# Start-up rework: more adjacency chunks loaded in pieces, quarter-size products for the first five halves, bias spread by a matmul, and batch 0's split shared out in two steps

A Trainium2 kernel in raw Bass, reviewed for correctness before it was run.

## The reference

~~~python
import numpy as np
import jax
import jax.numpy as jnp
def _softmax(x, axis=-1):
    return jax.nn.softmax(x, axis=axis)
def _gelu(x):
    return jax.nn.gelu(x, approximate=True)
def _silu(x):
    return jax.nn.silu(x)
def _sigmoid(x):
    return jax.nn.sigmoid(x)
def _layernorm(x, axis=-1, eps=1e-05):
    m = jnp.mean(x, axis=axis, keepdims=True)
    v = jnp.var(x, axis=axis, keepdims=True)
    return (x - m) / jnp.sqrt(v + eps)
def _scatter_add(tgt, idx, src, axis=0):
    return tgt.at[idx].add(src)
def _segment_sum(src, seg, n):
    return jax.ops.segment_sum(src, seg, n)
kernel_name = 'mk_adj_resnorm_d1_adj_r2_f619af'
def setup_inputs(seed: int=0):
    np.random.seed(seed)
    _w = jnp.asarray
    def _rec_inputs():
        import jax
        import jax.numpy as jnp
        _gk = jax.random.key(seed)
        x = -0.0002928 + 1 * jax.random.normal(jax.random.fold_in(_gk, 1), (8, 1024, 128), jnp.float32)
        _w = (1.0 + jnp.arange(1024, dtype=jnp.float32)) ** (-0.5)
        _w = _w / _w.mean()
        _pij = jnp.clip(0.015625 * _w[:, None] * _w[None, :], 0.0, 1.0)
        _a = jax.random.uniform(jax.random.fold_in(_gk, 2), (8, 1024, 1024)) < _pij
        adj = _a.astype(jnp.int32)
        return (x, adj)
    x, adj = _rec_inputs()
    def _L0_gnn_setup():
        import jax, jax.numpy as jnp
        import numpy as np
        B, N, D_IN, D_OUT, R = (8, 1024, 128, 128, 4)
        key = jax.random.key(seed)
        k1, k2, k3, k4 = jax.random.split(key, 4)
        x = jax.random.normal(k1, (B, N, D_IN), dtype=jnp.float32)
        adj = jnp.zeros((1,), dtype=jnp.float32)
        relation = jax.random.randint(k2, (B, N, N), 0, R + 1, dtype=jnp.int32)
        weight = jax.random.normal(k3, (R, D_IN, D_OUT), dtype=jnp.float32) * 0.05
        bias = jax.random.normal(k4, (D_OUT,), dtype=jnp.float32) * 0.05
        return {'x': x, 'adj': adj, 'relation': relation, 'weight': weight, 'bias': bias}
    _L0_gnn_all = _L0_gnn_setup()
    _L0_gnn_in = {k: v for k, v in _L0_gnn_all.items() if k in ('adj', 'weight', 'bias')}
    del _L0_gnn_all
    return {'x': x, 'adj': adj, 'L0_gnn_adj': _L0_gnn_in['adj'], 'L0_gnn_weight': _L0_gnn_in['weight'], 'L0_gnn_bias': _L0_gnn_in['bias']}
def reference(x, adj, L0_gnn_adj, L0_gnn_weight, L0_gnn_bias):
    import jax
    import jax.numpy as jnp
    def _L0_gnn_ref(x, adj, relation, weight, bias):
        import jax, jax.numpy as jnp
        import numpy as np
        B, N, D_IN, D_OUT, R = (8, 1024, 128, 128, 4)
        rel_ids = jnp.arange(1, weight.shape[0] + 1, dtype=relation.dtype)
        masks = (relation[None] == rel_ids[:, None, None, None]).astype(x.dtype)
        h = jnp.einsum('rbnm,bmd->rbnd', masks, x)
        y = jnp.einsum('rbnd,rdo->bno', h, weight)
        return y + bias
    x = _layernorm(x + _L0_gnn_ref(x, L0_gnn_adj, adj, L0_gnn_weight, L0_gnn_bias), axis=-1)
    return x
_drawn_inputs = setup_inputs
def setup_inputs(seed=0):
    import zlib
    import numpy as np
    out = dict(_drawn_inputs(seed))
    spreads = {}
    factors = {}
    for name, (base, spread) in spreads.items():
        noise = np.random.default_rng([zlib.crc32(name.encode()), seed]).standard_normal(out[name].shape)
        drawn = base * np.exp(spread * noise) if base else spread * noise
        out[name] = jnp.asarray(drawn.astype(out[name].dtype))
    for name, factor in factors.items():
        out[name] = (out[name] * factor).astype(out[name].dtype)
    return out
~~~

## The kernel before

This version passed the check below.

~~~python
import concourse.bass as bass
from concourse import mybir
from contextlib import ExitStack
WORD = 4
CH = 4
PARTS = 3
ONE_BITS = 0x38
OTHER_BITS = 0xFFFFFFFF ^ (ONE_BITS * 0x01010101)
def relational_layer(nc, x, adj, weight, bias, out):
    fp32, bf16, fp8 = mybir.dt.float32, mybir.dt.bfloat16, mybir.dt.float8e4
    i32, u32 = mybir.dt.int32, mybir.dt.uint32
    ALU, ACT, AX = mybir.AluOpType, mybir.ActivationFunctionType, mybir.AxisListType
    B, N, D = x.shape
    R = weight.shape[0]
    P = 128
    TILES = N // P
    J = N // (WORD * P)
    O = TILES // CH
    HT = 2 * O
    UNITS = CH * B
    HALVES = 2 * B
    NADJ = 8
    NX = 5
    NMASK = 4
    NMT = 6
    NTOTAL = 3
    NBANK = 3
    NTP = 3
    PIECED = 2
    NY = 2
    BANK = 512
    EPS = 1e-5
    LAST = B - 1
    x_p = x.rearrange("b (p t) d -> b p (t d)", p=P)
    out_p = out.rearrange("b (p t) d -> b p (t d)", p=P)
    adj_p = adj.rearrange("b (p c o) m -> b c p (o m)", p=P, c=CH)
    ctx = ExitStack()
    with ctx:
        def sb(name, shape, dt):
            return ctx.enter_context(nc.sbuf_tensor(name, shape, dt))
        def pb(name, shape, dt):
            return ctx.enter_context(nc.psum_tensor(name, shape, dt))
        def sem(name):
            return ctx.enter_context(nc.semaphore(name))
        adj_sb = sb("adj_sb", [P, NADJ, O * N], i32)
        mask = sb("mask", [P, NMASK, O * N], fp8)
        maskT = sb("maskT", [P, NMT, J, O, P, WORD], fp8)
        x_sb = sb("x_sb", [P, NX, TILES, D], fp32)
        x_rest = sb("x_rest", [P, 2, TILES, D], fp32)
        x_fine = sb("x_fine", [P, 2, TILES, D], bf16)
        x_bias = sb("x_bias", [P, 2, TILES, D], fp32)
        h_sb = sb("h_sb", [P, 2, HT, P], fp32)
        w_sb = sb("w_sb", [P, R, D], fp32)
        bias_sb = sb("bias_sb", [P, D], fp32)
        identity = sb("identity", [P, P], fp32)
        ones = sb("ones", [P, P], fp32)
        power = sb("power", [P, TILES], fp32)
        total = sb("total", [P, NTOTAL, TILES, D], fp32)
        stats = sb("stats", [P, 2, TILES, 6], fp32)
        mean_var = sb("mean_var", [P, 2, TILES, 2], fp32)
        var_eps = sb("var_eps", [P, 2, TILES], fp32)
        minus_mean = sb("minus_mean", [P, 2, TILES], fp32)
        scale = sb("scale", [P, 2, TILES], fp32)
        shift = sb("shift", [P, 2, TILES], fp32)
        out_sb = sb("out_sb", [P, B, TILES, D], fp32)
        h_all = out_sb[:, B - R:B]
        seen = sb("seen", [P, BANK], u32)
        above = sb("above", [P, 2], fp32)
        warm = sb("warm", [P, BANK], bf16)
        scratch = sb("scratch", [P, 1], fp32)
        flag = sb("flag", [1, 1], i32)
        h_ps = pb("h_ps", [P, NBANK, BANK], fp32)
        y_ps = pb("y_ps", [P, NY, HT, D], fp32)
        tp_ps = pb("tp_ps", [P, NTP, BANK], fp32)
        weights_loaded = sem("weights_loaded")
        bias_loaded = sem("bias_loaded")
        const_set = sem("const_set")
        x_loaded = [sem(f"x_loaded{s}") for s in range(NX)]
        warm_set = sem("warm_set")
        piece_loaded = [sem(f"piece_loaded{n}") for n in range(PIECED * O)]
        piece_masked = sem("piece_masked")
        piece_turned = sem("piece_turned")
        piece_evacuated = sem("piece_evacuated")
        adj_loaded = [sem(f"adj_loaded{s}") for s in range(NADJ)]
        masked = sem("masked")
        turned = sem("turned")
        evacuated = sem("evacuated")
        collected = sem("collected")
        rest_made = sem("rest_made")
        x_split = sem("x_split")
        biased = sem("biased")
        multiplied = sem("multiplied")
        h_copied = sem("h_copied")
        projected = sem("projected")
        added = sem("added")
        measured = sem("measured")
        aggregated = sem("aggregated")
        var_ready = sem("var_ready")
        negated = sem("negated")
        scaled = sem("scaled")
        shifted = sem("shifted")
        normed = sem("normed")
        act_normed = sem("act_normed")
        stored = sem("stored")
        flag_step = sem("flag_step")
        flag_counted = sem("flag_counted")
        flag_ready = sem("flag_ready")
        g_loaded = sem("g_loaded")
        g_rest_made = sem("g_rest_made")
        g_split = sem("g_split")
        g_masked = sem("g_masked")
        g_turned = sem("g_turned")
        g_evacuated = sem("g_evacuated")
        g_multiplied = sem("g_multiplied")
        g_h_copied = sem("g_h_copied")
        g_projected = sem("g_projected")
        g_added = sem("g_added")
        g_measured = sem("g_measured")
        g_aggregated = sem("g_aggregated")
        g_var_ready = sem("g_var_ready")
        g_scaled = sem("g_scaled")
        g_normed = sem("g_normed")
        g_stored = sem("g_stored")
        ALL = slice(0, TILES)
        HALF = [slice(0, HT), slice(HT, TILES)]
        QUARTER = [slice(c * O, (c + 1) * O) for c in range(CH)]
        def flat(tiles):
            return tiles.rearrange("p t d -> p (t d)")
        def upper(values):
            return values.bitcast(bf16).rearrange("p t (d two) -> p t two d", two=2)[:, :, 1, :]
        def load_adj(eng, b, ch, slot, done):
            eng.dma_start(adj_sb[:, slot], adj_p[b, ch]).then_inc(done, 16)
        def load_x(eng, b, slot, done):
            eng.dma_start(flat(x_sb[:, slot]), x_p[b]).then_inc(done, 16)
        def store(eng, b, place, tiles, done):
            eng.dma_start(out_p[b][:, tiles.start * D:tiles.stop * D], flat(out_sb[:, place, tiles])).then_inc(done, 16)
        def take_rest(eng, x_slot, slot, done):
            eng.tensor_tensor(x_rest[:, slot], x_sb[:, x_slot], upper(x_sb[:, x_slot]), ALU.subtract).then_inc(done, 1)
        def take_fine(eng, slot, done):
            eng.tensor_tensor(x_fine[:, slot], x_rest[:, slot], upper(x_rest[:, slot]), ALU.subtract).then_inc(done, 1)
        def add_bias(x_slot, slot, done):
            nc.gpsimd.tensor_tensor(x_bias[:, slot], x_sb[:, x_slot],
                                    bias_sb[:, :].unsqueeze(1).to_broadcast([P, TILES, D]), ALU.add).then_inc(done, 1)
        def convert_chunk(slot, done):
            nc.scalar.activation(mask[:, slot % NMASK], adj_sb[:, slot % NADJ], ACT.Copy, saturate=False).then_inc(done, 1)
        def turn_words(slot, bank, tiles, done):
            words = mask[:, slot].bitcast(fp32).rearrange("p (o k j) -> p o j k", o=O, j=J)
            for j in range(J):
                for o in tiles:
                    place = (j * O + o) * P
                    last = nc.tensor.transpose(tp_ps[:, bank, place:place + P], words[:, o, j], identity[:, :])
            last.then_inc(done, 1)
        def evacuate(bank, place, done):
            nc.vector.tensor_copy(maskT[:, place].rearrange("k j o p e -> k (j o p e)").bitcast(u32),
                                  tp_ps[:, bank].bitcast(u32)).then_inc(done, 1)
        def evacuate_tile(bank, place, o, done):
            nc.vector.tensor_copy(maskT[:, place, :, o].rearrange("k j p e -> k j (p e)").bitcast(u32),
                                  tp_ps[:, bank].bitcast(u32).rearrange("k (j o p) -> k j o p", j=J, o=O)[:, :, o]).then_inc(done, 1)
        def part_products(part, x_slot, slot, places, bank):
            n = (places.stop - places.start) * O * P
            for t in range(TILES):
                x_t = (upper(x_sb[:, x_slot]), upper(x_rest[:, slot]), x_fine[:, slot])[part][:, t, :]
                m_t = maskT[:, places, t // WORD, :, :, t % WORD].rearrange("k c o p -> k c (o p)")
                last = nc.tensor.matmul(h_ps[:, bank, 0:n], x_t, m_t,
                                        start=(part == 0 and t == 0), stop=(part == PARTS - 1 and t == TILES - 1))
            return last
        def project(h_of, y, relations, tiles, done, by):
            for n, s in enumerate(range(tiles.start, tiles.stop)):
                for r in range(relations):
                    last = nc.tensor.matmul(y[:, n, :], h_of(r)[:, s], w_sb[:, r, :],
                                            start=(r == 0), stop=(r == relations - 1))
            last.then_inc(done, by)
        def measure_rows(slot, place, tiles, done, by):
            for s in range(tiles.start, tiles.stop):
                last = nc.vector.bn_stats(stats[:, slot, s, :], total[:, place, s, :])
            last.then_inc(done, by)
        def aggregate_rows(slot, tiles, done, by):
            for s in range(tiles.start, tiles.stop):
                last = nc.vector.bn_aggr(mean_var[:, slot, s, :], stats[:, slot, s, :])
            last.then_inc(done, by)
        def lift_variance(slot, tiles, done, by):
            nc.vector.tensor_scalar(var_eps[:, slot, tiles], mean_var[:, slot, tiles, 1], EPS, None, ALU.add).then_inc(done, by)
        def row_scales(slot, tiles, done, by):
            nc.gpsimd.tensor_tensor(scale[:, slot, tiles], var_eps[:, slot, tiles], power[:, tiles], ALU.pow).then_inc(done, by)
        def normalize(b, slot, place, tiles, done, by):
            for s in tiles:
                last = nc.vector.tensor_scalar(out_sb[:, b, s, :], total[:, place, s, :], mean_var[:, slot, s, 0:1],
                                               scale[:, slot, s:s + 1], ALU.subtract, ALU.mult)
            last.then_inc(done, by)
        def bank_of(hf, c=0):
            return (hf + 2 if hf > 1 else 2 * hf) % NBANK if c == 0 else (bank_of(hf) + c) % NBANK
        def tp_bank(u, o=0):
            return (PIECED * O + u - PIECED if u >= PIECED else O * u + o) % NTP
        def gathered(u):
            return u + 1 + PIECED * (O - 1) if u >= PIECED else O * u + 1
        def wait_chunk(eng, by_piece, by_chunk, u):
            if u >= PIECED:
                eng.wait_ge(by_chunk, u - PIECED + 1)
            else:
                eng.wait_ge(by_piece, O * (u + 1))
        block = ctx.enter_context(nc.Block())
        @block.sync
        def _(sp):
            def load_unit(u):
                if u >= NADJ:
                    wait_chunk(sp, piece_masked, masked, u - NADJ)
                load_adj(sp, u // CH, u % CH, u % NADJ, adj_loaded[u % NADJ])
            def load_batch(b):
                if b >= NX:
                    sp.wait_ge(multiplied, CH * (b - NX + 1))
                    sp.wait_ge(biased, b - NX + 1)
                load_x(sp, b, b % NX, x_loaded[b % NX])
            def load_piece(u, o):
                sp.dma_start(adj_sb[:, u, o * N:(o + 1) * N],
                             adj_p[0, u][:, o * N:(o + 1) * N]).then_inc(piece_loaded[O * u + o], 16)
            load_piece(0, 0)
            load_piece(0, 1)
            load_batch(0)
            load_piece(1, 0)
            load_piece(1, 1)
            for u in range(PIECED, UNITS):
                load_unit(u)
                if u == CH:
                    sp.dma_start(bias_sb[:, :], bias.unsqueeze(0).to_broadcast([P, D])).then_inc(bias_loaded, 16)
                    sp.dma_start(w_sb[:, 0, :], weight[0]).then_inc(weights_loaded, 16)
                if u == 3:
                    load_batch(1)
                if u > 1 and u % CH == 1 and u // CH + 1 < B:
                    load_batch(u // CH + 1)
            for b in range(LAST):
                sp.wait_ge(normed, CH * (b + 1))
                sp.wait_ge(act_normed, CH * (b + 1))
                store(sp, b, b, ALL, stored)
            sp.wait_ge(normed, CH * LAST + 2)
            sp.wait_ge(act_normed, CH * LAST + 2)
            store(sp, LAST, LAST, HALF[0], stored)
            for c in range(2):
                sp.wait_ge(normed, CH * LAST + 3 + c)
                sp.wait_ge(act_normed, CH * LAST + 3)
                store(sp, LAST, LAST, QUARTER[2 + c], stored)
            sp.wait_ge(flag_ready, 1)
            again = sp.value_load(flag[0:1, 0:1], min_val=0, max_val=P)
            sp.wait_ge(stored, 16 * (LAST + 3))
            with sp.If(again > 0):
                sp.dma_start(w_sb[:, 1:R, :], weight[1:R].rearrange("r d o -> d r o")).then_inc(weights_loaded, 16)
                sp.sem_inc(g_stored, 16)
                with sp.Fori(0, B) as b:
                    sp.wait_ge(g_stored, 16 * (b + 1))
                    load_x(sp, b, 0, g_loaded)
                    for ch in range(CH):
                        load_adj(sp, b, ch, ch, g_loaded)
                    sp.wait_ge(g_normed, b + 1)
                    store(sp, b, 0, ALL, g_stored)
                sp.wait_ge(g_stored, 16 * (B + 1))
            sp.end_ifs()
        @block.gpsimd
        def _(pool):
            nc.gpsimd.memset(warm[:, :], 0.0).then_inc(warm_set, 1)
            nc.gpsimd.memset(power[:, :], -0.5).then_inc(const_set, 1)
            nc.gpsimd.memset(ones[:, :], 1.0).then_inc(const_set, 1)
            pool.wait_ge(const_set, 2)
            nc.gpsimd.affine_select(identity[:, :], ones[:, :], [[-1, P]], ALU.is_equal, 0.0, base=0,
                                    channel_multiplier=1).then_inc(const_set, 1)
            def rest(b):
                pool.wait_ge(x_loaded[b % NX], 16 * (b // NX + 1))
                if b >= 2:
                    pool.wait_ge(multiplied, CH * (b - 1))
                else:
                    pool.wait_ge(x_split, 1)
                take_rest(nc.gpsimd, b % NX, b % 2, rest_made)
            def fine(b):
                pool.wait_ge(rest_made, b + 1)
                take_fine(nc.gpsimd, b % 2, x_split)
            def bias_on(b):
                pool.wait_ge(x_loaded[b % NX], 16 * (b // NX + 1))
                if b >= 2:
                    pool.wait_ge(added, CH * (b - 1))
                add_bias(b % NX, b % 2, biased)
            def scales(b, tiles, count, by):
                pool.wait_ge(var_ready, count)
                if b >= 2:
                    pool.wait_ge(normed, CH * (b - 1))
                    pool.wait_ge(act_normed, CH * (b - 1))
                nc.gpsimd.tensor_scalar(minus_mean[:, b % 2, tiles], mean_var[:, b % 2, tiles, 0], -1.0, 0.0,
                                        ALU.mult, ALU.add).then_inc(negated, by)
                row_scales(b % 2, tiles, scaled, by)
                pool.wait_ge(scaled, count)
                pool.wait_ge(negated, count)
                nc.gpsimd.tensor_tensor(shift[:, b % 2, tiles], minus_mean[:, b % 2, tiles], scale[:, b % 2, tiles],
                                        ALU.mult).then_inc(shifted, by)
            def scales_half(hf):
                scales(hf // 2, HALF[hf % 2], 2 * (hf + 1), 2)
            pool.wait_ge(bias_loaded, 16)
            bias_on(0)
            for b in range(B):
                if b + 1 < B:
                    rest(b + 1)
                if b >= 1:
                    scales_half(2 * b - 1)
                if b + 1 < B:
                    fine(b + 1)
                    bias_on(b + 1)
                scales_half(2 * b)
            scales(LAST, QUARTER[2], 2 * (HALVES - 1) + 1, 1)
            pool.wait_ge(var_ready, 2 * HALVES)
            row_scales(LAST % 2, QUARTER[3], scaled, 1)
            pool.wait_ge(flag_ready, 1)
            again = pool.value_load(flag[0:1, 0:1], min_val=0, max_val=P)
            with pool.If(again > 0):
                with pool.Fori(0, B) as b:
                    pool.wait_ge(g_loaded, 16 * (1 + CH) * (b + 1))
                    take_rest(nc.gpsimd, 0, 0, g_rest_made)
                    add_bias(0, 0, g_split)
                    pool.wait_ge(g_rest_made, b + 1)
                    take_fine(nc.gpsimd, 0, g_split)
                    pool.wait_ge(g_var_ready, b + 1)
                    row_scales(0, ALL, g_scaled, 1)
            pool.end_ifs()
        @block.scalar
        def _(act):
            def convert(u):
                act.wait_ge(adj_loaded[u % NADJ], 16 * (u // NADJ + (1 if u % NADJ >= PIECED else 0)))
                if u >= NMASK:
                    wait_chunk(act, piece_turned, turned, u - NMASK)
                convert_chunk(u, masked)
            def copy_half(hf):
                act.wait_ge(multiplied, 2 * (hf + 1))
                if hf >= 2:
                    act.wait_ge(projected, 2 * (hf - 1))
                nc.scalar.copy(h_sb[:, hf % 2].rearrange("d t p -> d (t p)"), h_ps[:, bank_of(hf)]).then_inc(h_copied, 2)
            def copy_quarter(hf, c):
                act.wait_ge(multiplied, 2 * hf + c + 1)
                if hf >= 2:
                    act.wait_ge(projected, 2 * (hf - 1))
                nc.scalar.copy(h_sb[:, hf % 2, QUARTER[c]].rearrange("d t p -> d (t p)"),
                               h_ps[:, bank_of(hf, c), 0:O * P]).then_inc(h_copied, 1)
            def finish(b, tiles, count, by):
                act.wait_ge(shifted, count)
                for s in tiles:
                    last = nc.scalar.activation(out_sb[:, b, s, :], total[:, b % NTOTAL, s, :], ACT.Identity,
                                                bias=shift[:, b % 2, s:s + 1], scale=scale[:, b % 2, s:s + 1])
                last.then_inc(act_normed, by)
            def finish_half(hf):
                finish(hf // 2, range(HT * (hf % 2) + 1, HT * (hf % 2) + HT, O), 2 * (hf + 1), 2)
            for u in range(PIECED):
                for o in range(O):
                    act.wait_ge(piece_loaded[O * u + o], 16)
                    nc.scalar.activation(mask[:, u, o * N:(o + 1) * N], adj_sb[:, u, o * N:(o + 1) * N],
                                         ACT.Copy, saturate=False).then_inc(piece_masked, 1)
            convert(2)
            copy_quarter(0, 0)
            convert(3)
            copy_quarter(0, 1)
            convert(4)
            convert(5)
            copy_quarter(1, 0)
            copy_quarter(1, 1)
            convert(6)
            convert(7)
            finish_half(0)
            convert(8)
            for hf in range(2, HALVES - 1):
                copy_half(hf)
                if 2 * hf + 5 < UNITS:
                    convert(2 * hf + 5)
                finish_half(hf - 1)
                if 2 * hf + 6 < UNITS:
                    convert(2 * hf + 6)
            copy_quarter(HALVES - 1, 0)
            copy_quarter(HALVES - 1, 1)
            finish_half(HALVES - 2)
            finish(LAST, (HT + 1,), 2 * (HALVES - 1) + 1, 1)
            act.wait_ge(flag_ready, 1)
            again = act.value_load(flag[0:1, 0:1], min_val=0, max_val=P)
            with act.If(again > 0):
                with act.Fori(0, B) as b:
                    with act.Fori(0, R) as r:
                        for half in range(2):
                            act.wait_ge(g_multiplied, 2 * R * b + 2 * r + half + 1)
                            nc.scalar.copy(h_all[:, r, HALF[half]].rearrange("d t p -> d (t p)"),
                                           h_ps[:, half]).then_inc(g_h_copied, 1)
            act.end_ifs()
        @block.vector
        def _(dve):
            nc.vector.memset(seen[:, :], 0).then_inc(collected, 1)
            def collect(u):
                dve.wait_ge(collected, gathered(u))
                nc.vector.tensor_tensor(seen[:, :], seen[:, :], tp_ps[:, tp_bank(u)].bitcast(u32),
                                        ALU.bitwise_or).then_inc(collected, 1)
            def collect_piece(u, o):
                words = seen[:, :].rearrange("k (j o p) -> k j o p", j=J, o=O)[:, :, o]
                turned_words = tp_ps[:, tp_bank(u, o)].bitcast(u32).rearrange("k (j o p) -> k j o p", j=J, o=O)[:, :, o]
                dve.wait_ge(collected, O * u + o + 1)
                nc.vector.tensor_tensor(words, words, turned_words, ALU.bitwise_or).then_inc(collected, 1)
            def empty_piece(u, o):
                dve.wait_ge(piece_turned, O * u + o + 1)
                evacuate_tile(tp_bank(u, o), u, o, piece_evacuated)
            def empty_bank(u):
                dve.wait_ge(turned, u - PIECED + 1)
                if u >= NMT:
                    dve.wait_ge(multiplied, 2 * ((u - NMT) // 2 + 1))
                evacuate(tp_bank(u), u % NMT, evacuated)
                collect(u)
            def add(b, y, c_slice, hf, count, by):
                dve.wait_ge(projected, count)
                dve.wait_ge(biased, b + 1)
                if hf % 2 == 0 and b >= NTOTAL:
                    dve.wait_ge(act_normed, CH * (b - NTOTAL + 1))
                tiles = slice(HT * (hf % 2) + O * c_slice.start, HT * (hf % 2) + O * c_slice.stop)
                nc.vector.tensor_tensor(total[:, b % NTOTAL, tiles], y, x_bias[:, b % 2, tiles], ALU.add).then_inc(added, by)
            def measure(b, tiles, count, by):
                dve.wait_ge(added, count)
                measure_rows(b % 2, b % NTOTAL, tiles, measured, by)
            def variances(b, tiles, count, by):
                dve.wait_ge(measured, count)
                aggregate_rows(b % 2, tiles, aggregated, by)
                dve.wait_ge(aggregated, count)
                lift_variance(b % 2, tiles, var_ready, by)
            def finish(b, tiles, count, by):
                dve.wait_ge(scaled, count)
                normalize(b, b % 2, b % NTOTAL, tiles, normed, by)
            def add_half(hf):
                add(hf // 2, y_ps[:, hf % 2], slice(0, 2), hf, 2 * (hf + 1), 2)
            def measure_half(hf):
                if hf >= 4:
                    dve.wait_ge(shifted, 2 * (hf - 3))
                measure(hf // 2, HALF[hf % 2], 2 * (hf + 1), 2)
                variances(hf // 2, HALF[hf % 2], 2 * (hf + 1), 2)
            def finish_half(hf):
                finish(hf // 2, range(HT * (hf % 2), HT * (hf % 2) + HT, O), 2 * (hf + 1), 2)
            def add_quarter(c):
                add(LAST, y_ps[:, (1 + c) % NY, 0:O], slice(c, c + 1), HALVES - 1, 2 * (HALVES - 1) + c + 1, 1)
            def measure_quarter(c):
                count = 2 * (HALVES - 1) + c + 1
                measure(LAST, QUARTER[2 + c], count, 1)
                variances(LAST, QUARTER[2 + c], count, 1)
            def finish_quarter(c, tiles):
                finish(LAST, tiles, 2 * (HALVES - 1) + c + 1, 1)
            def find_others():
                dve.wait_ge(collected, gathered(UNITS))
                nc.vector.tensor_scalar(seen[:, :], seen[:, :], OTHER_BITS, None, ALU.bitwise_and).then_inc(flag_step, 1)
                dve.wait_ge(flag_step, 1)
                nc.vector.reduce_max(above[:, 0:1], seen[:, :], AX.X).then_inc(flag_step, 1)
                dve.wait_ge(flag_step, 2)
                nc.vector.tensor_scalar(above[:, 1:2], above[:, 0:1], 0.0, None, ALU.is_gt).then_inc(flag_step, 1)
            empty_piece(0, 0)
            empty_piece(0, 1)
            dve.wait_ge(x_loaded[0], 16)
            take_rest(nc.vector, 0, 0, rest_made)
            collect_piece(0, 0)
            dve.wait_ge(rest_made, 1)
            take_fine(nc.vector, 0, x_split)
            empty_piece(1, 0)
            collect_piece(0, 1)
            empty_piece(1, 1)
            collect_piece(1, 0)
            collect_piece(1, 1)
            for hf in range(HALVES - 1):
                empty_bank(2 * hf + 2)
                if hf >= 1:
                    add_half(hf - 1)
                empty_bank(2 * hf + 3)
                if hf >= 1:
                    measure_half(hf - 1)
                if hf >= 2:
                    finish_half(hf - 2)
            find_others()
            finish_half(HALVES - 3)
            add_half(HALVES - 2)
            measure_half(HALVES - 2)
            add_quarter(0)
            measure_quarter(0)
            finish_half(HALVES - 2)
            add_quarter(1)
            measure_quarter(1)
            finish_quarter(0, (HT,))
            finish_quarter(1, (HT + O, HT + O + 1))
            dve.wait_ge(flag_counted, 1)
            nc.vector.tensor_copy(flag[:, :], tp_ps[0:1, 0, 0:1]).then_inc(flag_ready, 1)
            dve.wait_ge(flag_ready, 1)
            again = dve.value_load(flag[0:1, 0:1], min_val=0, max_val=P)
            with dve.If(again > 0):
                with dve.Fori(0, B) as b:
                    dve.wait_ge(g_loaded, 16 * (1 + CH) * (b + 1))
                    nc.vector.memset(scratch[:, :], 0.0)
                    for r in range(R):
                        for ch in range(CH):
                            k = CH * R * b + CH * r + ch
                            if r > 0:
                                dve.wait_ge(g_turned, k - NMASK + 1)
                                nc.vector.memset(scratch[:, :], 0.0)
                            nc.vector.tensor_scalar(mask[:, ch], adj_sb[:, ch], float(r + 1), None, ALU.is_equal,
                                                    saturate=False).then_inc(g_masked, 1)
                            dve.wait_ge(g_turned, k + 1)
                            if r > 0:
                                dve.wait_ge(g_multiplied, 2 * R * b + 2 * r + ch // 2 - 1)
                            evacuate(ch % NTP, ch, g_evacuated)
                    dve.wait_ge(g_projected, 2 * (b + 1))
                    dve.wait_ge(g_split, 2 * (b + 1))
                    for half in range(2):
                        last = nc.vector.tensor_tensor(total[:, 0, HALF[half]], y_ps[:, half], x_bias[:, 0, HALF[half]], ALU.add)
                    last.then_inc(g_added, 1)
                    dve.wait_ge(g_added, b + 1)
                    measure_rows(0, 0, ALL, g_measured, 1)
                    dve.wait_ge(g_measured, b + 1)
                    nc.vector.memset(scratch[:, :], 0.0)
                    aggregate_rows(0, ALL, g_aggregated, 1)
                    dve.wait_ge(g_aggregated, b + 1)
                    lift_variance(0, ALL, g_var_ready, 1)
                    dve.wait_ge(g_scaled, b + 1)
                    normalize(0, 0, 0, range(TILES), g_normed, 1)
            dve.end_ifs()
        @block.tensor
        def _(pe):
            def x_ready(part, b):
                if part == 0:
                    pe.wait_ge(x_loaded[b % NX], 16 * (b // NX + 1))
                elif part == 1:
                    pe.wait_ge(rest_made, b + 1)
                else:
                    pe.wait_ge(x_split, b + 1)
            def turn(u):
                before = u - NTP if u >= PIECED + NTP else (u + 1 - PIECED) // O
                pe.wait_ge(masked, u - PIECED + 1)
                wait_chunk(pe, piece_evacuated, evacuated, before)
                pe.wait_ge(collected, gathered(before + 1))
                turn_words(u % NMASK, tp_bank(u), range(O), turned)
            def project_half(hf):
                pe.wait_ge(h_copied, 2 * (hf + 1))
                if hf >= 2:
                    pe.wait_ge(added, 2 * (hf - 1))
                project(lambda r: h_sb[:, hf % 2], y_ps[:, hf % 2], 1, HALF[0], projected, 2)
            def project_quarter(hf, c):
                pe.wait_ge(h_copied, 2 * hf + c + 1)
                pe.wait_ge(added, 2 * (hf - 1 + c))
                project(lambda r: h_sb[:, hf % 2], y_ps[:, (1 + c) % NY], 1, QUARTER[c], projected, 1)
            def products_half(hf):
                b = hf // 2
                place = 2 * hf % NMT
                wait_chunk(pe, piece_evacuated, evacuated, 2 * hf + 1)
                for part in range(PARTS):
                    if hf % 2 == 0:
                        x_ready(part, b)
                    last = part_products(part, b % NX, b % 2, slice(place, place + 2), bank_of(hf))
                    if part == 0:
                        turn(2 * hf + 2)
                    if part == 1:
                        project_half(hf - 1)
                        turn(2 * hf + 3)
                last.then_inc(multiplied, 2)
            def products_quarter(hf, c):
                b = hf // 2
                place = (2 * hf + c) % NMT
                wait_chunk(pe, piece_evacuated, evacuated, 2 * hf + c)
                for part in range(PARTS):
                    if hf % 2 == 0 and c == 0:
                        x_ready(part, b)
                    last = part_products(part, b % NX, b % 2, slice(place, place + 1), bank_of(hf, c))
                last.then_inc(multiplied, 1)
            def keep_warm(times):
                for _ in range(times):
                    nc.tensor.matmul(h_ps[:, NBANK - 1, :], warm[:, 0:P], warm[:, :], start=True, stop=True)
            pe.wait_ge(warm_set, 1)
            keep_warm(9)
            pe.wait_ge(const_set, 3)
            def turn_piece(u, o):
                pe.wait_ge(piece_masked, O * u + o + 1)
                if O * u + o >= NTP:
                    pe.wait_ge(piece_evacuated, O * u + o - NTP + 1)
                    pe.wait_ge(collected, O * u + o - NTP + 2)
                turn_words(u, tp_bank(u, o), (o,), piece_turned)
            turn_piece(0, 0)
            keep_warm(2)
            turn_piece(0, 1)
            keep_warm(2)
            products_quarter(0, 0)
            turn_piece(1, 0)
            turn_piece(1, 1)
            products_quarter(0, 1)
            turn(2)
            products_quarter(1, 0)
            turn(3)
            pe.wait_ge(weights_loaded, 16)
            project_half(0)
            products_quarter(1, 1)
            turn(4)
            turn(5)
            for hf in range(2, HALVES - 1):
                products_half(hf)
            products_quarter(HALVES - 1, 0)
            project_half(HALVES - 2)
            project_quarter(HALVES - 1, 0)
            products_quarter(HALVES - 1, 1)
            pe.wait_ge(flag_step, 3)
            nc.tensor.matmul(tp_ps[0:1, 0, 0:1], above[:, 1:2], ones[:, 0:1], start=True, stop=True).then_inc(flag_counted, 1)
            project_quarter(HALVES - 1, 1)
            pe.wait_ge(flag_ready, 1)
            again = pe.value_load(flag[0:1, 0:1], min_val=0, max_val=P)
            with pe.If(again > 0):
                pe.wait_ge(weights_loaded, 32)
                with pe.Fori(0, B) as b:
                    with pe.Fori(0, R) as r:
                        for half in range(2):
                            for ch in (2 * half, 2 * half + 1):
                                pe.wait_ge(g_masked, CH * R * b + CH * r + ch + 1)
                                turn_words(ch, ch % NTP, range(O), g_turned)
                            pe.wait_ge(g_split, 2 * (b + 1))
                            nc.tensor.matmul(h_ps[:, half, 0:1], x_fine[:, 0, 0, :], x_fine[:, 0, 0, 0:1],
                                             start=True, stop=True)
                            pe.wait_ge(g_evacuated, CH * R * b + CH * r + 2 * half + 2)
                            nc.tensor.matmul(h_ps[:, half, 0:1], x_fine[:, 0, 0, :], x_fine[:, 0, 0, 0:1],
                                             start=True, stop=True)
                            for part in range(PARTS):
                                last = part_products(part, 0, 0, slice(2 * half, 2 * half + 2), half)
                            last.then_inc(g_multiplied, 1)
                            pe.wait_ge(g_h_copied, 2 * R * b + 2 * r + half + 1)
                            pe.wait_ge(flag_ready, 1)
                    for half in range(2):
                        project(lambda r: h_all[:, r], y_ps[:, half], R, HALF[half], g_projected, 1)
            pe.end_ifs()
_INS = ['x', 'adj', 'L0_gnn_weight', 'L0_gnn_bias']
def kernel(**inputs):
    import numpy as _np
    import concourse.bacc as _bacc
    from concourse import mybir as _mybir
    from concourse.bass_utils import run_bass_kernel_spmd as _run
    nc = _bacc.Bacc("TRN2", target_bir_lowering=False, num_devices=1)
    arrays, args = {}, []
    for name in _INS:
        a = _np.ascontiguousarray(inputs[name])
        arrays[f"in_{name}_dram"] = a
        args.append(nc.dram_tensor(f"in_{name}_dram", a.shape, _mybir.dt.from_np(a.dtype), kind="ExternalInput").ap())
    x = inputs['x']
    out = nc.dram_tensor("out_0_dram", x.shape, _mybir.dt.from_np(_np.dtype(x.dtype)), kind="ExternalOutput").ap()
    relational_layer(nc, *args, out)
    r = _run(nc, [arrays], core_ids=[0])
    return r.results[0]["out_0_dram"]
~~~

## The change

The change shortens the start of the kernel by feeding the TensorEngine in smaller steps. All four chunks of batch 0 now arrive and are turned piece by piece, and the first `EARLY = 5` halves are multiplied as quarters with transposes and projections placed between their parts. The bias is loaded as one row and spread over partitions by a ones-matmul that ScalarE copies out. Batch 0's residual split on VectorE is cut into two tile ranges, so the first products can begin earlier, and GpSimd starts batch 1's split as soon as its x is loaded.

~~~diff
--- before.py
+++ after.py
@@ -25,9 +25,10 @@
     NMT = 6
     NTOTAL = 3
     NBANK = 3
     NTP = 3
-    PIECED = 2
+    PIECED = 4
+    EARLY = 5
     NY = 2
     BANK = 512
     EPS = 1e-5
     LAST = B - 1
@@ -51,8 +52,9 @@
         x_bias = sb("x_bias", [P, 2, TILES, D], fp32)
         h_sb = sb("h_sb", [P, 2, HT, P], fp32)
         w_sb = sb("w_sb", [P, R, D], fp32)
         bias_sb = sb("bias_sb", [P, D], fp32)
+        bias_row = sb("bias_row", [1, D], fp32)
         identity = sb("identity", [P, P], fp32)
         ones = sb("ones", [P, P], fp32)
         power = sb("power", [P, TILES], fp32)
         total = sb("total", [P, NTOTAL, TILES, D], fp32)
@@ -73,8 +75,10 @@
         y_ps = pb("y_ps", [P, NY, HT, D], fp32)
         tp_ps = pb("tp_ps", [P, NTP, BANK], fp32)
         weights_loaded = sem("weights_loaded")
         bias_loaded = sem("bias_loaded")
+        bias_spread = sem("bias_spread")
+        bias_set = sem("bias_set")
         const_set = sem("const_set")
         x_loaded = [sem(f"x_loaded{s}") for s in range(NX)]
         warm_set = sem("warm_set")
         piece_loaded = [sem(f"piece_loaded{n}") for n in range(PIECED * O)]
@@ -85,8 +89,10 @@
         masked = sem("masked")
         turned = sem("turned")
         evacuated = sem("evacuated")
         collected = sem("collected")
+        rest_begun = sem("rest_begun")
+        fine_begun = sem("fine_begun")
         rest_made = sem("rest_made")
         x_split = sem("x_split")
         biased = sem("biased")
         multiplied = sem("multiplied")
@@ -133,12 +139,14 @@
         def load_x(eng, b, slot, done):
             eng.dma_start(flat(x_sb[:, slot]), x_p[b]).then_inc(done, 16)
         def store(eng, b, place, tiles, done):
             eng.dma_start(out_p[b][:, tiles.start * D:tiles.stop * D], flat(out_sb[:, place, tiles])).then_inc(done, 16)
-        def take_rest(eng, x_slot, slot, done):
-            eng.tensor_tensor(x_rest[:, slot], x_sb[:, x_slot], upper(x_sb[:, x_slot]), ALU.subtract).then_inc(done, 1)
-        def take_fine(eng, slot, done):
-            eng.tensor_tensor(x_fine[:, slot], x_rest[:, slot], upper(x_rest[:, slot]), ALU.subtract).then_inc(done, 1)
+        def take_rest(eng, x_slot, slot, done, tiles=ALL):
+            eng.tensor_tensor(x_rest[:, slot, tiles], x_sb[:, x_slot, tiles], upper(x_sb[:, x_slot])[:, tiles],
+                              ALU.subtract).then_inc(done, 1)
+        def take_fine(eng, slot, done, tiles=ALL):
+            eng.tensor_tensor(x_fine[:, slot, tiles], x_rest[:, slot, tiles], upper(x_rest[:, slot])[:, tiles],
+                              ALU.subtract).then_inc(done, 1)
         def add_bias(x_slot, slot, done):
             nc.gpsimd.tensor_tensor(x_bias[:, slot], x_sb[:, x_slot],
                                     bias_sb[:, :].unsqueeze(1).to_broadcast([P, TILES, D]), ALU.add).then_inc(done, 1)
         def convert_chunk(slot, done):
@@ -155,11 +163,11 @@
                                   tp_ps[:, bank].bitcast(u32)).then_inc(done, 1)
         def evacuate_tile(bank, place, o, done):
             nc.vector.tensor_copy(maskT[:, place, :, o].rearrange("k j p e -> k j (p e)").bitcast(u32),
                                   tp_ps[:, bank].bitcast(u32).rearrange("k (j o p) -> k j o p", j=J, o=O)[:, :, o]).then_inc(done, 1)
-        def part_products(part, x_slot, slot, places, bank):
+        def part_products(part, x_slot, slot, places, bank, tiles=ALL):
             n = (places.stop - places.start) * O * P
-            for t in range(TILES):
+            for t in range(tiles.start, tiles.stop):
                 x_t = (upper(x_sb[:, x_slot]), upper(x_rest[:, slot]), x_fine[:, slot])[part][:, t, :]
                 m_t = maskT[:, places, t // WORD, :, :, t % WORD].rearrange("k c o p -> k c (o p)")
                 last = nc.tensor.matmul(h_ps[:, bank, 0:n], x_t, m_t,
                                         start=(part == 0 and t == 0), stop=(part == PARTS - 1 and t == TILES - 1))
@@ -187,11 +195,14 @@
                 last = nc.vector.tensor_scalar(out_sb[:, b, s, :], total[:, place, s, :], mean_var[:, slot, s, 0:1],
                                                scale[:, slot, s:s + 1], ALU.subtract, ALU.mult)
             last.then_inc(done, by)
         def bank_of(hf, c=0):
-            return (hf + 2 if hf > 1 else 2 * hf) % NBANK if c == 0 else (bank_of(hf) + c) % NBANK
+            return (CH * EARLY // 2 + hf - EARLY if hf >= EARLY else 2 * hf) % NBANK if c == 0 else (bank_of(hf) + c) % NBANK
         def tp_bank(u, o=0):
             return (PIECED * O + u - PIECED if u >= PIECED else O * u + o) % NTP
+        def last_in_bank(u):
+            turned_before = PIECED * O + u - PIECED - NTP
+            return turned_before // O if turned_before < PIECED * O else u - NTP
         def gathered(u):
             return u + 1 + PIECED * (O - 1) if u >= PIECED else O * u + 1
         def wait_chunk(eng, by_piece, by_chunk, u):
             if u >= PIECED:
@@ -213,20 +224,21 @@
             def load_piece(u, o):
                 sp.dma_start(adj_sb[:, u, o * N:(o + 1) * N],
                              adj_p[0, u][:, o * N:(o + 1) * N]).then_inc(piece_loaded[O * u + o], 16)
             load_piece(0, 0)
+            sp.dma_start(bias_row[:, :], bias.unsqueeze(0)).then_inc(bias_loaded, 16)
             load_piece(0, 1)
             load_batch(0)
-            load_piece(1, 0)
-            load_piece(1, 1)
+            for u in range(1, PIECED):
+                for o in range(O):
+                    load_piece(u, o)
+            load_batch(1)
+            sp.dma_start(w_sb[:, 0, :], weight[0]).then_inc(weights_loaded, 16)
             for u in range(PIECED, UNITS):
                 load_unit(u)
-                if u == CH:
-                    sp.dma_start(bias_sb[:, :], bias.unsqueeze(0).to_broadcast([P, D])).then_inc(bias_loaded, 16)
-                    sp.dma_start(w_sb[:, 0, :], weight[0]).then_inc(weights_loaded, 16)
-                if u == 3:
-                    load_batch(1)
-                if u > 1 and u % CH == 1 and u // CH + 1 < B:
+                if u == 2 * CH - 1:
+                    load_batch(2)
+                if u > 2 * CH and u % CH == 1 and u // CH + 1 < B:
                     load_batch(u // CH + 1)
             for b in range(LAST):
                 sp.wait_ge(normed, CH * (b + 1))
                 sp.wait_ge(act_normed, CH * (b + 1))
@@ -264,10 +276,8 @@
             def rest(b):
                 pool.wait_ge(x_loaded[b % NX], 16 * (b // NX + 1))
                 if b >= 2:
                     pool.wait_ge(multiplied, CH * (b - 1))
-                else:
-                    pool.wait_ge(x_split, 1)
                 take_rest(nc.gpsimd, b % NX, b % 2, rest_made)
             def fine(b):
                 pool.wait_ge(rest_made, b + 1)
                 take_fine(nc.gpsimd, b % 2, x_split)
@@ -289,9 +299,9 @@
                 nc.gpsimd.tensor_tensor(shift[:, b % 2, tiles], minus_mean[:, b % 2, tiles], scale[:, b % 2, tiles],
                                         ALU.mult).then_inc(shifted, by)
             def scales_half(hf):
                 scales(hf // 2, HALF[hf % 2], 2 * (hf + 1), 2)
-            pool.wait_ge(bias_loaded, 16)
+            pool.wait_ge(bias_set, 1)
             bias_on(0)
             for b in range(B):
                 if b + 1 < B:
                     rest(b + 1)
@@ -341,26 +351,39 @@
                                                 bias=shift[:, b % 2, s:s + 1], scale=scale[:, b % 2, s:s + 1])
                 last.then_inc(act_normed, by)
             def finish_half(hf):
                 finish(hf // 2, range(HT * (hf % 2) + 1, HT * (hf % 2) + HT, O), 2 * (hf + 1), 2)
-            for u in range(PIECED):
-                for o in range(O):
-                    act.wait_ge(piece_loaded[O * u + o], 16)
-                    nc.scalar.activation(mask[:, u, o * N:(o + 1) * N], adj_sb[:, u, o * N:(o + 1) * N],
-                                         ACT.Copy, saturate=False).then_inc(piece_masked, 1)
-            convert(2)
+            def convert_piece(u, o):
+                act.wait_ge(piece_loaded[O * u + o], 16)
+                nc.scalar.activation(mask[:, u, o * N:(o + 1) * N], adj_sb[:, u, o * N:(o + 1) * N],
+                                     ACT.Copy, saturate=False).then_inc(piece_masked, 1)
+            convert_piece(0, 0)
+            convert_piece(0, 1)
+            act.wait_ge(bias_spread, 1)
+            nc.scalar.copy(bias_sb[:, :], y_ps[:, 1, 0, :]).then_inc(bias_set, 1)
+            convert_piece(1, 0)
+            convert_piece(1, 1)
+            convert_piece(2, 0)
+            convert_piece(2, 1)
             copy_quarter(0, 0)
-            convert(3)
+            convert_piece(3, 0)
+            convert_piece(3, 1)
             copy_quarter(0, 1)
-            convert(4)
-            convert(5)
             copy_quarter(1, 0)
-            copy_quarter(1, 1)
-            convert(6)
-            convert(7)
-            finish_half(0)
-            convert(8)
-            for hf in range(2, HALVES - 1):
+            for u in range(CH, 2 * EARLY):
+                convert(u)
+                copy_quarter((u - 1) // 2, (u - 1) % 2)
+                if u > CH and u % 2 == 0:
+                    finish_half((u - 6) // 2)
+            convert(2 * EARLY)
+            convert(2 * EARLY + 1)
+            copy_quarter(EARLY - 1, 1)
+            convert(2 * EARLY + 2)
+            finish_half(EARLY - 3)
+            convert(2 * EARLY + 3)
+            finish_half(EARLY - 2)
+            convert(2 * EARLY + 4)
+            for hf in range(EARLY, HALVES - 1):
                 copy_half(hf)
                 if 2 * hf + 5 < UNITS:
                     convert(2 * hf + 5)
                 finish_half(hf - 1)
@@ -443,26 +466,35 @@
                 nc.vector.reduce_max(above[:, 0:1], seen[:, :], AX.X).then_inc(flag_step, 1)
                 dve.wait_ge(flag_step, 2)
                 nc.vector.tensor_scalar(above[:, 1:2], above[:, 0:1], 0.0, None, ALU.is_gt).then_inc(flag_step, 1)
             empty_piece(0, 0)
+            dve.wait_ge(x_loaded[0], 16)
+            take_rest(nc.vector, 0, 0, rest_begun, HALF[0])
             empty_piece(0, 1)
-            dve.wait_ge(x_loaded[0], 16)
-            take_rest(nc.vector, 0, 0, rest_made)
+            take_rest(nc.vector, 0, 0, rest_made, HALF[1])
             collect_piece(0, 0)
+            dve.wait_ge(rest_begun, 1)
+            take_fine(nc.vector, 0, fine_begun, HALF[0])
             dve.wait_ge(rest_made, 1)
-            take_fine(nc.vector, 0, x_split)
+            take_fine(nc.vector, 0, x_split, HALF[1])
             empty_piece(1, 0)
             collect_piece(0, 1)
             empty_piece(1, 1)
             collect_piece(1, 0)
+            empty_piece(2, 0)
             collect_piece(1, 1)
-            for hf in range(HALVES - 1):
+            empty_piece(2, 1)
+            collect_piece(2, 0)
+            empty_piece(3, 0)
+            collect_piece(2, 1)
+            empty_piece(3, 1)
+            collect_piece(3, 0)
+            collect_piece(3, 1)
+            for hf in range(1, HALVES - 1):
                 empty_bank(2 * hf + 2)
-                if hf >= 1:
-                    add_half(hf - 1)
+                add_half(hf - 1)
                 empty_bank(2 * hf + 3)
-                if hf >= 1:
-                    measure_half(hf - 1)
+                measure_half(hf - 1)
                 if hf >= 2:
                     finish_half(hf - 2)
             find_others()
             finish_half(HALVES - 3)
@@ -519,17 +551,18 @@
                     pe.wait_ge(rest_made, b + 1)
                 else:
                     pe.wait_ge(x_split, b + 1)
             def turn(u):
-                before = u - NTP if u >= PIECED + NTP else (u + 1 - PIECED) // O
                 pe.wait_ge(masked, u - PIECED + 1)
-                wait_chunk(pe, piece_evacuated, evacuated, before)
-                pe.wait_ge(collected, gathered(before + 1))
+                wait_chunk(pe, piece_evacuated, evacuated, last_in_bank(u))
+                pe.wait_ge(collected, gathered(last_in_bank(u) + 1))
                 turn_words(u % NMASK, tp_bank(u), range(O), turned)
             def project_half(hf):
                 pe.wait_ge(h_copied, 2 * (hf + 1))
                 if hf >= 2:
                     pe.wait_ge(added, 2 * (hf - 1))
+                else:
+                    pe.wait_ge(bias_set, 1)
                 project(lambda r: h_sb[:, hf % 2], y_ps[:, hf % 2], 1, HALF[0], projected, 2)
             def project_quarter(hf, c):
                 pe.wait_ge(h_copied, 2 * hf + c + 1)
                 pe.wait_ge(added, 2 * (hf - 1 + c))
@@ -547,17 +580,22 @@
                     if part == 1:
                         project_half(hf - 1)
                         turn(2 * hf + 3)
                 last.then_inc(multiplied, 2)
+            def quarter_part(hf, c, part):
+                u, b = 2 * hf + c, hf // 2
+                if part == 0:
+                    wait_chunk(pe, piece_evacuated, evacuated, u)
+                    if NBANK <= u < 2 * EARLY:
+                        pe.wait_ge(h_copied, u - NBANK + 1)
+                if hf % 2 == 0 and c == 0:
+                    x_ready(part, b)
+                last = part_products(part, b % NX, b % 2, slice(u % NMT, u % NMT + 1), bank_of(hf, c))
+                if part == PARTS - 1:
+                    last.then_inc(multiplied, 1)
             def products_quarter(hf, c):
-                b = hf // 2
-                place = (2 * hf + c) % NMT
-                wait_chunk(pe, piece_evacuated, evacuated, 2 * hf + c)
                 for part in range(PARTS):
-                    if hf % 2 == 0 and c == 0:
-                        x_ready(part, b)
-                    last = part_products(part, b % NX, b % 2, slice(place, place + 1), bank_of(hf, c))
-                last.then_inc(multiplied, 1)
+                    quarter_part(hf, c, part)
             def keep_warm(times):
                 for _ in range(times):
                     nc.tensor.matmul(h_ps[:, NBANK - 1, :], warm[:, 0:P], warm[:, :], start=True, stop=True)
             pe.wait_ge(warm_set, 1)
@@ -569,24 +607,48 @@
                     pe.wait_ge(piece_evacuated, O * u + o - NTP + 1)
                     pe.wait_ge(collected, O * u + o - NTP + 2)
                 turn_words(u, tp_bank(u, o), (o,), piece_turned)
             turn_piece(0, 0)
+            pe.wait_ge(bias_loaded, 16)
+            nc.tensor.matmul(y_ps[:, 1, 0, :], ones[0:1, :], bias_row[:, :], start=True, stop=True).then_inc(bias_spread, 1)
             keep_warm(2)
             turn_piece(0, 1)
             keep_warm(2)
-            products_quarter(0, 0)
+            quarter_part(0, 0, 0)
+            pe.wait_ge(rest_begun, 1)
+            part_products(1, 0, 0, slice(0, 1), bank_of(0), HALF[0])
+            pe.wait_ge(rest_made, 1)
+            part_products(1, 0, 0, slice(0, 1), bank_of(0), HALF[1])
             turn_piece(1, 0)
+            pe.wait_ge(fine_begun, 1)
+            part_products(2, 0, 0, slice(0, 1), bank_of(0), HALF[0])
+            pe.wait_ge(x_split, 1)
+            part_products(2, 0, 0, slice(0, 1), bank_of(0), HALF[1]).then_inc(multiplied, 1)
             turn_piece(1, 1)
-            products_quarter(0, 1)
-            turn(2)
-            products_quarter(1, 0)
-            turn(3)
+            for u in range(1, PIECED - 1):
+                quarter_part(u // 2, u % 2, 0)
+                turn_piece(u + 1, 0)
+                quarter_part(u // 2, u % 2, 1)
+                turn_piece(u + 1, 1)
+                quarter_part(u // 2, u % 2, 2)
             pe.wait_ge(weights_loaded, 16)
             project_half(0)
             products_quarter(1, 1)
-            turn(4)
-            turn(5)
-            for hf in range(2, HALVES - 1):
+            turn(CH)
+            for u in range(CH, 2 * EARLY - 1):
+                quarter_part(u // 2, u % 2, 0)
+                quarter_part(u // 2, u % 2, 1)
+                if u % 2 == 1:
+                    project_half((u - 3) // 2)
+                turn(u + 1)
+                quarter_part(u // 2, u % 2, 2)
+            quarter_part(EARLY - 1, 1, 0)
+            turn(2 * EARLY)
+            quarter_part(EARLY - 1, 1, 1)
+            project_half(EARLY - 2)
+            turn(2 * EARLY + 1)
+            quarter_part(EARLY - 1, 1, 2)
+            for hf in range(EARLY, HALVES - 1):
                 products_half(hf)
             products_quarter(HALVES - 1, 0)
             project_half(HALVES - 2)
             project_quarter(HALVES - 1, 0)
~~~

## The check

The check is the build for the chip, then a run in the instruction-level simulator with its race detector on. The run must end, and the outputs must be finite and agree with the reference within bounds. The ways it can end:

A. it passes
B. a data race: two accesses to the same memory (SBUF, PSUM or DRAM) that nothing orders, a PSUM bank conflict among them
C. a semaphore race: a wait that different increments can meet, or an increment or clear that is not ordered with a wait and can change what the wait sees
D. deadlock or hang: instructions wait on each other for ever, whether the build finds the cycle, the simulator stops, or the run times out
E. NaN or inf turns up in an output or on the way
F. wrong values: finite, but they differ from the reference by more than the check allows
G. a read of memory that was never written or still holds another tile's data, or an access out of bounds
H. the build refuses the kernel: no space, an operand or instruction that the hardware rules do not allow, or a check of the builder such as low-precision accumulation
I. the chip stops the program with an error

## The review, before the run

**Split of x, `rest_made` and `x_split` (highest risk).** Each semaphore has two incrementing engines. VectorE handles batch 0: `take_rest(nc.vector, 0, 0, rest_made, HALF[1])` and `take_fine(nc.vector, 0, x_split, HALF[1])`. GpSimd handles batches 1 to 7.

Before, `rest(1)` ran `pool.wait_ge(x_split, 1)`, which put GpSimd's first increments after both of VectorE's. That branch is gone, so what still precedes `rest(1)` has to be traced:
- `bias_set` comes from ScalarE, after `bias_spread` from TensorE. TensorE's own waits up to there are `warm_set`, `const_set`, `piece_masked` and `bias_loaded`.
- `x_loaded[0]` and `x_loaded[1]` come from loads that sync issues without a wait.

No path passes through VectorE. GpSimd's increment of `rest_made` is therefore unordered with VectorE's. Two waits for value 1 can be met by either: `dve.wait_ge(rest_made, 1)`, and `pe.wait_ge(rest_made, 1)` ahead of the `HALF[1]` part-1 products. If GpSimd's came first, TensorE could read `x_rest[:, 0, 4:8]` unwritten.

`x_split` has the same fault. `fine(1)` waits for `rest_made >= 2`, which covers VectorE's rest but not its fine. So `pe.wait_ge(x_split, 1)` can also be met by GpSimd.

The x slots differ, so the data do not overlap; only the counts are confused. By time VectorE should win easily, since batch 1's x is queued behind six more pieces. Values would then come out right, but timing is not an ordering for a race detector. `rest_begun` and `fine_begun` have one writer each and are sound.

**`h_ps` banks.** Quarters use bank u % 3 and wait for `h_copied >= u - 2`, which is the copy of u - 3. Half 5 uses bank 1, last used by quarter 7; `project_half(3)` already waited for 8. Half 6 (bank 2, quarter 8) and half 7 (bank 0, quarter 9) are covered by `project_half(4)` waiting for 10. Quarters 30 and 31 use banks 2 and 0, whose halves 12 and 13 are copied. Safe.

**`tp_ps` banks.** Unit u has turn index u + 4. `last_in_bank` gives 2, 3, 3, 4 for u = 4 to 7. The waits become `piece_evacuated` 6, 8, 8 then `evacuated` 1, with `collected` 7, 9, 9, 10. `seen`'s memset plus eight pieces gives 9. Safe.

**`maskT`, `mask`, `adj_sb`.** Unit 6 reuses place 0 after `multiplied >= 2`. `convert(4)` reuses mask slot 0 after `piece_turned >= 2`. Unit 8 reuses adjacency slot 0 after `piece_masked >= 2`, and `convert(8)` expects 16 while `convert(12)` expects 32. All match.

**Bias path.** `ones` is set before `const_set` reaches 3. The K = 1 fp32 matmul writes `y_ps` bank 1, ScalarE reads it after `bias_spread`, and `project_half(1)` waits for `bias_set`. Safe.

**Deadlock.** Early order traced: TensorE's quarter 1 needs `piece_evacuated` 4, and both turns precede it. `turn(6)` needs `convert(6)`, which needs `multiplied` 5, already given. `turn(7)` needs ScalarE's `finish_half(0)`, fed by GpSimd from VectorE's `measure_half(0)`, and that needs only `turned` 2. `turn(9)` needs `finish_half(1)`, which needs `turned` 4. From half 5 the old steady state holds, with conversions to 14 and finishes to 3. No cycle.

**Loads.** Batches 2 to 7 are issued at u = 7, 9, 13, 17, 21, 25. Each is issued once.

**Space and numerics.** SBUF is about 180 KiB per partition, PSUM exactly eight banks, and semaphores well under the 256 on the core, of which some are reserved. The accumulation group of quarter 0 starts once and stops at part 2, tile 7; nothing else writes its bank in between.

**Least trusted:** `rest(b)` without its former `else` wait.

A 15%, B 7%, C 70%, D 3%, E 1%, F 1%, G 1%, H 2%, I 0%.

Forecast: C.

## The result

The version failed with a semaphore race.

~~~text
SemaphoreRace: Pool (I-226) increments semaphore 136:rest_made from 1 to 2 and is not ordered after DVE (I-717)'s wait for it >= 1, which can be met by DVE (I-711) (incremented it to 1) and also by this update: on hardware the wait may pass after either.
~~~

## The repair

A later version passed the same check. Against the failing version:

~~~diff
--- before.py
+++ after.py
@@ -277,6 +277,8 @@
                 pool.wait_ge(x_loaded[b % NX], 16 * (b // NX + 1))
                 if b >= 2:
                     pool.wait_ge(multiplied, CH * (b - 1))
+                else:
+                    pool.wait_ge(x_split, 1)
                 take_rest(nc.gpsimd, b % NX, b % 2, rest_made)
             def fine(b):
                 pool.wait_ge(rest_made, b + 1)
~~~

## Why

**The fault.** The change deletes two lines from `rest(b)` on GpSimd:

`else:` / `pool.wait_ge(x_split, 1)`

`rest_made` is incremented by two engines. VectorE raises it once for batch 0, at `take_rest(nc.vector, 0, 0, rest_made, HALF[1])`. GpSimd raises it for batches 1 to 7, at `take_rest(nc.gpsimd, b % NX, b % 2, rest_made)`. The waits count on batch 0's increment being the first.

**What GpSimd still waits for before `rest(1)`.**
- `const_set` is GpSimd's own semaphore.
- `bias_set` comes from ScalarE's copy, which waits for `bias_spread`. TensorE gives that after `warm_set`, `const_set`, `piece_masked` and `bias_loaded`.
- `x_loaded[0]` and `x_loaded[1]` come from loads that sync issues without any wait.
- `bias_on(0)` has no wait on `added`, because `b >= 2` is false.

None of these passes through VectorE, so GpSimd's first increment of `rest_made` is ordered neither before nor after VectorE's.

**How the message comes about.** In the simulated run VectorE's increment (I-711) took the count to 1, and GpSimd's (I-226) took it from 1 to 2. VectorE's `dve.wait_ge(rest_made, 1)` is the only VectorE wait for that value on this semaphore, so it is the wait the tool names as I-717. Nothing orders I-226 after that wait. Had GpSimd gone first, its increment would have made the count 1 and could have let the wait pass before VectorE's `take_rest` of batch 0's second half had finished.

By the code, two more waits are exposed. One is `pe.wait_ge(rest_made, 1)`. The other is `pe.wait_ge(x_split, 1)`, because `fine(1)` waits only for `rest_made >= 2`, which says nothing of VectorE's `take_fine`. The message names neither.

**The repair.** It puts back exactly the two deleted lines, and that version passed.

When GpSimd waits for `x_split >= 1` it has not yet incremented `x_split` itself, because `fine(1)` comes after `rest(1)` in its program. Only VectorE's `take_fine(nc.vector, 0, x_split, HALF[1])` can meet the wait. VectorE issues that after passing `dve.wait_ge(rest_made, 1)`. So GpSimd's increment now follows both VectorE's increment and the wait the tool named.

TensorE's wait for `rest_made >= 1` need not come before GpSimd's increment. The count reaches 1 only through VectorE, so whenever that wait passes, batch 0's rest is complete. `x_split` is settled in the same way: `fine(1)` follows GpSimd's wait for VectorE's increment.

This is a cure and not a way to silence the check. It supplies an order that the counts rely on.

**What has nothing to do with it.** The pieces (`PIECED`, `EARLY`), the new bank arithmetic, the bias row and its matmul, and the moved loads all stay as they are in the passing version. The half-wise split with `rest_begun` and `fine_begun` stays too. Each of those two semaphores has one incrementing engine.

**Not settled.** No run shows GpSimd's increment arriving first, nor wrong values. Whether the tool would have reported the TensorE waits next is not shown. What the restored wait costs in time is not shown. Separate semaphores for VectorE's batch 0 increments would be another way; not run.

## On a chip

It could do harm on a chip if GpSimd's increment came first: TensorE's `pe.wait_ge(rest_made, 1)` could then pass and its products read `x_rest[:, 0, 4:8]` before VectorE had written it, giving wrong values. This rests on the code and on the Trainium skill's "Trainium Architecture — The Big Picture", by which engines run in parallel and synchronize only through semaphores. Nothing shown says how likely that timing is, and in the simulated run VectorE came first.

## The review in hindsight

The review was right in both cause and letter. The deciding step was to take the deleted `else` branch as an ordering and ask what still preceded `rest(1)`. It followed `bias_set` back through ScalarE to TensorE, and `x_loaded` back to sync, and found that "No path passes through VectorE". It then listed the waits for value 1 that either engine could meet, and its first, `dve.wait_ge(rest_made, 1)`, is the one the tool reported.

It also kept timing apart from order. It expected VectorE to win in time and still did not count that as an ordering. The message bears this out, since GpSimd's increment went from 1 to 2.

The checks it closed elsewhere are consistent with the repair: the banks, the pieces and the bias path were left unchanged, and that version, with one more wait on GpSimd, passed without a deadlock.

## What to carry to other kernels

When a change deletes or moves a wait, list every semaphore the waiting engine increments later, and see whether another engine increments the same one. If two engines share a counting semaphore, each wait for a low value needs a proof that the intended increment comes first. Trace that proof back through waits, since a late load or a slow engine is not an order. A wait that looks needless for the data may be what keeps the counts apart.
